# A change to a kernel

A Trainium2 kernel in raw Bass. Each change is traced through the code before it is run; then its result is given, and at the end why.

## The inputs

From the reference program:

~~~python
kernel_name = 'mk_prb_d1_jaxref_r8_7a434a'
_drawn_inputs = setup_inputs
def setup_inputs(seed: int=0):
    np.random.seed(seed)
    _w = jnp.asarray
    def _L0_attn_setup():
        import jax, jax.numpy as jnp
        import numpy as np
        B, N, D = (8, 128, 512)
        H = 8
        HEAD_DIM = D // H
        E = HEAD_DIM // H
        key = jax.random.key(seed)
        ks = jax.random.split(key, 7)
        s = 0.02
        return {'x': jax.random.normal(ks[0], (B, N, D), dtype=jnp.float32), 'Wqk_w': jax.random.normal(ks[1], (2 * HEAD_DIM, D), dtype=jnp.float32) * s, 'Wqk_b': jnp.zeros((2 * HEAD_DIM,), dtype=jnp.float32), 'Wv_w': jax.random.normal(ks[2], (HEAD_DIM, D), dtype=jnp.float32) * s, 'Wv_b': jnp.zeros((HEAD_DIM,), dtype=jnp.float32), 'Wo_w': jax.random.normal(ks[3], (D, HEAD_DIM), dtype=jnp.float32) * s, 'Wo_b': jnp.zeros((D,), dtype=jnp.float32)}
    _L0_attn_in = _L0_attn_setup()
    def _L0_ffn_setup():
        import jax, jax.numpy as jnp
        import numpy as np
        TOP_K = 2
        key = jax.random.key(seed)
        k0, k1, k2 = jax.random.split(key, 3)
        B, S, D, H, E = (4, 256, 512, 512, 8)
        sc = 1.0 / np.sqrt(D).astype(np.float32)
        x = jax.random.normal(k0, (B, S, D), dtype=jnp.float32)
        W_gate = jax.random.normal(k1, (D, E), dtype=jnp.float32) * sc
        b_gate = jnp.zeros((E,), dtype=jnp.float32)
        W_e = jax.random.normal(k2, (E, D, H), dtype=jnp.float32) * sc
        b_e = jnp.zeros((E, H), dtype=jnp.float32)
        return {'x': x, 'W_gate': W_gate, 'b_gate': b_gate, 'W_e': W_e, 'b_e': b_e}
    _L0_ffn_in = _L0_ffn_setup()
    _d = {'L0_attn_x': _L0_attn_in['x'], 'L0_attn_Wqk_w': _L0_attn_in['Wqk_w'], 'L0_attn_Wqk_b': _L0_attn_in['Wqk_b'], 'L0_attn_Wv_w': _L0_attn_in['Wv_w'], 'L0_attn_Wv_b': _L0_attn_in['Wv_b'], 'L0_attn_Wo_w': _L0_attn_in['Wo_w'], 'L0_attn_Wo_b': _L0_attn_in['Wo_b'], 'L0_ffn_W_gate': _L0_ffn_in['W_gate'], 'L0_ffn_b_gate': _L0_ffn_in['b_gate'], 'L0_ffn_W_e': _L0_ffn_in['W_e'], 'L0_ffn_b_e': _L0_ffn_in['b_e']}
    _x0 = _d['L0_attn_x']
    _d['L0_attn_x'] = jax.random.normal(jax.random.fold_in(jax.random.key(seed), 1), (4, 512, 512), dtype=_x0.dtype)
    del _x0
    return _d
def setup_inputs(seed=0):
    import zlib
    import numpy as np
    out = dict(_drawn_inputs(seed))
    spreads = {'L0_attn_Wqk_b': (0.0, 0.8),
     'L0_attn_Wv_b': (0.0, 0.8),
     'L0_attn_Wo_b': (0.0, 0.1),
     'L0_ffn_b_gate': (0.0, 0.1),
     'L0_ffn_b_e': (0.0, 0.1)}
    factors = {'L0_attn_Wqk_w': 8.0, 'L0_attn_Wv_w': 8.0, 'L0_attn_Wo_w': 8.0}
    for name, (base, spread) in spreads.items():
        noise = np.random.default_rng([zlib.crc32(name.encode()), seed]).standard_normal(out[name].shape)
        drawn = base * np.exp(spread * noise) if base else spread * noise
        out[name] = jnp.asarray(drawn.astype(out[name].dtype))
    for name, factor in factors.items():
        out[name] = (out[name] * factor).astype(out[name].dtype)
    return out
~~~

## The kernel

This version passes the check below. Parts that the changes do not touch are left out, as marked.

~~~python
from contextlib import ExitStack
import concourse.bass as bass
from concourse import mybir
F32 = mybir.dt.float32
F32R = mybir.dt.float32r
BF16 = mybir.dt.bfloat16
F16 = mybir.dt.float16
I32 = mybir.dt.int32
U32 = mybir.dt.uint32
ALU = mybir.AluOpType
ACT = mybir.ActivationFunctionType
AX = mybir.AxisListType
P = 128
B, N, D = 4, 512, 512
T = B * N
NT = T // P
KC = D // P
H, HE = 8, 8
HD = H * HE
G = 2
HG = H // G
NE, F = 8, 512
QT = N // P
NS = (2 * T + NE * (P - 1)) // P
NSE = NS + NS % 2
NF = 8
NC = 2 * NT
EPS = 1e-5
BY_128 = 1.5 * 2.0 ** 30
VC = HE + 1
V0 = 2 * HD
GC = V0 + H * VC
PW = GC + NE
RI = 6
RW = 5
RING = 3
GROUPS = ((0, 2), (2, 4), (4, 6), (6, 8), (8, 12), (12, 16))
RX = 14
XF = 12
LATE = 4
NW = 2 * LATE
SCALES_AT = {0: 4, 2: 5}
SPLIT_STEP = dict(zip((5, 7, 9, 11, 13, 15), range(NW - 2)))
W_STEP = {0: 0, 1: 1, 3: 2, 5: 3, 7: 4, 9: 5, 11: 6, 12: 7}
LATE_STEP = {13: (LATE,), 14: (LATE + 1,), 15: (LATE + 2, LATE + 3)}
TOPS_AT = {8: (0,), **{i: (2 * i - 17, 2 * i - 16) for i in range(9, NT)}}
AFTER = NE - 1
K_LAY, Q_LAY = (0, 1, 1, 1), (0, 2, 0, 2)
FREE_0, FREE_1 = NT, 2 * NT
SCORES_AT = 5, 21
FIRST_UNIT_AT = NS - 2
assert SCORES_AT[0] + H * QT // 2 <= SCORES_AT[1] and SCORES_AT[1] + H * QT // 2 <= FIRST_UNIT_AT
TURNED_AT = {(0, 1): ("max", 1, 1), (0, 5): ("k", 3, 0), (0, 7): ("q", 3, 0), (1, 0): ("max", 2, 0), (1, 1): ("k", 3, 1), (1, 4): ("q", 3, 1), (2, 0): ("max", 2, 1), (2, 7): ("max", 3, 0), (3, 3): ("max", 3, 1)}
OUT_AT = (("o", 1), ("turn", 3), ("out", 5), ("out", 5), ("out", 7), ("out", 7))
LAST_OUT_AT = (("o", 2), ("turn", 3), ("out", 4), ("out", 4), ("out", 6), ("out", 7))
TURNS_AT = {18: ("k", 1), 20: ("q", 1), 32: ("k", 2), 34: ("q", 2)}
SCORES_IN = (0, 0, 2, 2, 2, 2, 1, 2, 1, 2, 1, 0, 1, 1, 2, 1, 2, 0, 2, 0, 1, 2, 0, 2, 1, 1, 1, 1, 2, 0, 1, 1, 1, 2, 2, 0, 2, 1, 2, 2, 2, 1, 1, 1, 0, 2, 0, 2, 1, 2, 1, 2, 0, 0, 0, 0, 0, 0, 0, 0, 0, 0, 0, 0)
FREE_AT = {e: (2 * T + (e + 1) * (P - 1)) // P for e in (3, 4, 5)}
BY_ROWS = [(b, g) for b in range(B - 1) for g in range(G)]
def attention_and_experts(nc, x, wqk, bqk, wv, bv, wo, bo, wg, bg, we, be, out):
    x_rows = x.rearrange("b n d -> (b n) d")
    out_rows = out.rearrange("b n d -> (b n) d")
    xn_dram = nc.dram_tensor("xn_rows", (T, D), F32).ap()
    y_dram = nc.dram_tensor("expert_rows", (NS * P, F), F32).ap()
    ctx = ExitStack()
    with ctx:
        def sb(name, shape, dt, where=ctx):
            return where.enter_context(nc.sbuf_tensor(name, shape, dt))
        def sem(name):
            return ctx.enter_context(nc.semaphore(name))
        ident = sb("ident", [P, P], F32)
        ones = sb("ones", [P, P], BF16)
        const_era = ExitStack()
        before = sb("before", [P, P], BF16, const_era)
# ... lines 75 to 80 left out
        wo_hi = sb("wo_hi", [P, D], F32R)
        wo_lo = sb("wo_lo", [P, D], F32R)
# ... lines 83 to 140 left out
        res = sb("res", [P, 4, D], F32)
# ... lines 142 to 155 left out
        o_t = sb("o_t", [P, N], F32R)
        acc = sb("acc", [P, NT, D], F32)
# ... lines 158 to 162 left out
        ps_l = ctx.enter_context(nc.psum_tensor("ps_l", [P, 4, 512], F32))
        ps_r = ctx.enter_context(nc.psum_tensor("ps_r", [P, RING, 512], F32))
        ps_o = ctx.enter_context(nc.psum_tensor("ps_o", [P, 512], F32))
# ... lines 166 to 221 left out
        misc_filled = sem("misc_filled")
# ... lines 223 to 231 left out
        o_kept = sem("o_kept")
# ... lines 233 to 238 left out
        last_made = sem("last_made")
        res_out = [sem(f"res_out{s}") for s in range(4)]
        def first_values(b):
            return v_first[:, b - 1] if b else v_first_0[:]
        def second_values(b):
            return v_second[:, QT * (b - 1):QT * b] if b else v_second_0[:]
        def unit_jobs(b, u):
            jobs = [TURNED_AT[b, u]] if (b, u) in TURNED_AT else []
            parts = [0]
            for kind, at in (() if b == 0 else LAST_OUT_AT if b == B - 1 else OUT_AT):
                if at == u:
                    jobs.append((kind, b - 1, parts[0] if kind == "out" else 0))
                parts[0] += kind == "out"
            if (b, u) == (B - 1, 2 * HG - 2):
                jobs.append(("o", b, 0))
            return jobs
        def tile_jobs(n):
            if n in TURNS_AT:
                kind, b = TURNS_AT[n]
                return [(kind, b, g) for g in range(G)]
            return {14: [("max", 0, 0)], 22: [("max", 0, 1)], 30: [("max", 1, 0)],
                    FIRST_UNIT_AT: [("first", 0, j) for j in range(HG)]}.get(n, [])
        def batch_scores(b, first, count):
            return [("score", b, HG * (a // (HG * QT)) + a % HG, a // HG % QT) for a in range(first, first + count)]
        def tile_scores(n):
            for b in range(2):
                k = n - SCORES_AT[b]
                if 0 <= k < H * QT // 2 and k % 2 == 0:
                    return batch_scores(b, 2 * k, HG)
            return []
        def tile_maxima(n):
            for b in range(2):
                k = n - SCORES_AT[b]
                if 0 <= k < H * QT // 2:
                    return batch_scores(b, 2 * k, 2)
            return []
        def spread_scores():
            halves = [[] for t in range(2 * 2 * HG * B)]
            left = [("score", b, g * HG + j, i) for b in range(2, B) for g in range(G) for i in range(QT) for j in range(HG)]
            for t, count in enumerate(SCORES_IN):
                for _ in range(count):
                    taken = [item[2] % HG for item in halves[t]] + [2 * (t % 2), 2 * (t % 2) + 1]
                    item = [item for item in left if item[2] % HG not in taken][0]
                    left.remove(item)
                    halves[t].append(item)
            return halves
        half_scores = spread_scores()
        TAIL = ("o", 0), ("o", 1), ("turn", 0), ("out", 0), ("turn", 1), ("out", 1), ("out", 2), ("out", 3)
        LAST = 2 * HG * B - 1
        query_halves = [slice(N // 2 * part, N // 2 * (part + 1)) for part in range(2)]
        ring = [("k", 0, 0), ("k", 0, 1), ("q", 0, 0), ("q", 0, 1)]
        for n in range(NS):
            ring += tile_scores(n) + tile_jobs(n)
        for b in range(B):
            for u in range(2 * HG):
                t = 2 * (2 * HG * b + u)
                ring += half_scores[t] + unit_jobs(b, u) + half_scores[t + 1]
        in_tiles = 4 + sum(len(tile_scores(n) + tile_jobs(n)) for n in range(NS))
        last_jobs = [job for u in range(HG, 2 * HG) for job in unit_jobs(B - 1, u)]
        in_bank = {item: n % (RING + 1) if n < in_tiles else (n - in_tiles) % RING for n, item in enumerate(ring)}
        in_bank |= {job: n % (RING - 1) for n, job in enumerate(last_jobs)}
        user_before = {item: [other for other in ring[:n] if in_bank[other] == in_bank[item]][-1:] for n, item in enumerate(ring)}
        KEPT = ("k", "q", "max", "turn", "first")
# ... lines 302 to 306 left out
        def ring_bank(item):
            return ps_r[:, in_bank[item], :] if in_bank[item] < RING else ps_o[:]
        def wait_kept(eng, item):
            if item[0] in KEPT:
                eng.wait_ge(freed_by_act, act_no[item] + 1)
            else:
                eng.wait_ge(freed_by_dve, dve_no[item] + 1)
        def wait_bank(eng, item):
            for other in user_before[item]:
                wait_kept(eng, other)
        def wait_moved(eng, b, g):
            eng.wait_ge(max_moved, 16 * 2 * QT * (G * b + g + 1))
        def wait_filled(eng, job):
            eng.wait_ge(misc_filled, misc_no[job] + 1)
        def wait_tail(eng, kind, part):
            eng.wait_ge(misc_filled, len(misc_no) + TAIL.index((kind, part)) + 1)
        first_half_2 = ps_r[:, in_bank[ring[0]], 0:D // 2]
        def logit_pair(half):
            return (ps_t, ps_y)[half]
        def last_sums(part):
            return (ps_o[:], ps_r[:, RING - 1, :])[part]
        def tail_bank(i):
            return (ps_l[:, 2, :], ps_r[:, 2, :], ps_o[:], ps_l[:, 3, :])[i]
        def v_columns(ap):
            return ap[:, :, V0:GC].rearrange("p c (h e) -> p c h e", e=VC)
        ramp_ps, lower_ps = ps_t[:, 0, 0:NSE], ps_t[:, 0, NE * NE:2 * NE * NE].rearrange("p (e f) -> p e f", e=NE)
        pairs_ps, tokens_ps = ps_t[:, 0, P:2 * P], ps_t[:, 0, 3 * P + 2 * NC:3 * P + 3 * NC]
        ramp_pairs = pairs_ps.bitcast(F16).rearrange("p (c k) -> p c k", k=2)
        token_pairs = tokens_ps[:, 0:NC // 2].bitcast(F16).rearrange("p (j k) -> p j k", k=2)
        place = ps_t[:, 0, 2 * P:2 * P + NT * NE].rearrange("p (i e) -> p i e", e=NE)
        slot_f = ps_t[:, 0, 3 * P:3 * P + NC].rearrange("p (r i) -> p r i", r=2)
        assert NSE <= NE * NE and 2 * NE * NE <= P and NT * NE <= P and T <= 2 ** 11 and (NT - 2) % 2 == 0
        slot_t = ps_t[:, 0, 3 * P + NC:3 * P + 2 * NC].rearrange("p (r i) -> p r i", r=2)
        wp_ps = ps_r[:, 0:2, :].rearrange("p a (c n) -> p (a c) n", c=2)[:, :, 0:3 * HD]
        def x_buf(i):
            at = i % RX
            if at < RI:
                return row_in[:, at, :]
            return w_split[:, NE - 1, (at - RI) // KC, (at - RI) % KC, :].bitcast(F32)
        def x_landed(eng, i):
            eng.wait_ge(x_in[i % RX], 16 * (i // RX + 1))
# ... lines 348 to 354 left out
        def by_columns(w):
            return w[:].rearrange("k (p c) -> k c p", c=KC)
        def weight_buf(n):
            return w_split[:, NE - 2, 0, n, :].bitcast(F32)
        def norm_group(i):
            return [first <= i < end for first, end in GROUPS].index(True)
        def lay_out(eng, step, steps, b, which):
            s, first, hi_at, lo_at, laid = ((0, 0.0, (2, 10), 18, q_laid[b]) if which == "q" else
                                            (1, 1.0, (2, 18), 10, k_laid[b]))
            exact = proj[:, QT * b:QT * (b + 1), 0:2 * HD].rearrange("p i (h e s) -> p i h e s", e=HE, s=2)[:, :, :, :, s]
            heads = lay[(Q_LAY if which == "q" else K_LAY)[b]][:].rearrange("p i (h c) -> p i h c", c=32)
            for at in hi_at:
                eng.tensor_copy(heads[:, :, :, at:at + HE].bitcast(F32R), exact).then_inc(step, 1)
            eng.memset(heads[:, :, :, 0:2], first).then_inc(step, 1)
            steps[0] += 3
            eng.wait_ge(step, steps[0])
            eng.tensor_tensor(heads[:, :, :, lo_at:lo_at + HE], exact, heads[:, :, :, hi_at[0]:hi_at[0] + HE],
                              ALU.subtract).then_inc(laid, 1)
        block = ctx.enter_context(nc.Block())
        @block.sync
        def _(sp):
            def load_x(i):
                if i >= RX:
                    sp.wait_ge(xn_made, i - RX + 1)
                sp.dma_start(x_buf(i), x_rows[i * P:(i + 1) * P, :]).then_inc(x_in[i % RX], 16)
            def load_w(c):
                if c >= RW:
                    sp.wait_ge(w_hi_made, c - RW + 1)
                e, half = divmod(c, 2)
                src = we[e].rearrange("(c p) h -> p c h", p=P)[:, 2 * half:2 * half + 2, :]
                sp.dma_start(w_split[:, e, 1, 2 * half:2 * half + 2, :].bitcast(F32), src).then_inc(w_in[c % RW], 16)
            def load_late(e):
                if e == NE - 1:
                    sp.wait_ge(xn_made, RX)
                sp.dma_start(w_split[:, e, 1, :, :].bitcast(F32), we[e].rearrange("(c p) h -> p c h", p=P)).then_inc(late_in[e - LATE], 16)
            for i in range(XF):
                load_x(i)
            for i in range(NT):
                sp.wait_ge(xn_made, i + 1)
                sp.dma_start(xn_dram[i * P:(i + 1) * P, :], row_mid[:, i % 4, :]).then_inc(xn_out[i % 4], 16)
                if i + XF < NT:
                    load_x(i + XF)
# ... lines 397 to 400 left out
            def load_bias_e(k):
                es = slice(NE // 2 * k, NE // 2 * (k + 1))
                sp.dma_start(bias_e[:, es, :], be[es, :].rearrange("(a e) h -> a e h", a=1).to_broadcast([P, NE // 2, F])).then_inc(bias_e_in[k], 16)
            sp.wait_ge(projected, NT)
            sp.wait_ge(proj_kept, NT)
            load_bias_e(0)
            sp.wait_ge(rows_turned, 2)
            load_bias_e(1)
            def move_max(b, g):
                if (b, g) != (0, 0):
                    sp.wait_ge(max_moved, 16 * 2 * QT * (G * b + g))
                wait_kept(sp, ("max", b, g))
                for s in range(2):
                    for i in range(QT):
                        rows = slice((s * QT + i) * HG, (s * QT + i + 1) * HG)
                        sp.dma_start(q_t[b][s:P:32, g, i * P:(i + 1) * P].bitcast(F32), max_rows[rows, g, :].bitcast(F32)).then_inc(max_moved, 16)
            def load_acc(i):
                sp.dma_start(acc[:, i, :], x_rows[i * P:(i + 1) * P, :]).then_inc(acc_in[i], 16)
            MOVES_AT = {15: (0, 0), 23: (0, 1), 31: (1, 0)}
            ACC_AT = {FREE_AT[3] - 1: range(0, 7), FREE_AT[4] - 1: range(7, 15), FREE_AT[5] - 1: range(15, NT)}
            for n in range(NS):
                sp.wait_ge(y_done, n + 1)
                sp.dma_start(y_dram[n * P:(n + 1) * P, :], row_mid[:, n % 4, :]).then_inc(y_out[n % 4], 16)
                if n in MOVES_AT:
                    move_max(*MOVES_AT[n])
                for i in ACC_AT.get(n, ()):
                    load_acc(i)
            def store(i):
                if i < NT - QT:
                    wait_kept(sp, ("out", i // QT, i % QT))
                elif i < NT - 1:
                    sp.wait_ge(res_made, i - (NT - QT) + 1)
                else:
                    sp.wait_ge(last_made, 1)
                sp.dma_start(out_rows[i * P:(i + 1) * P, :], res[:, i % 4, :]).then_inc(res_out[i % 4], 16)
            move_max(1, 1)
            move_max(2, 0)
            for i in range(NT):
                if i == QT:
                    move_max(2, 1)
                store(i)
            for s in range(4):
                sp.wait_ge(res_out[s], 16 * NT // 4)
        @block.gpsimd
        def _(pool):
            steps = [0]
            def link(ins):
                steps[0] += 1
                ins.then_inc(pool_step, 1)
                pool.wait_ge(pool_step, steps[0])
            link(pool.memset(ident[:], 0.0))
            pool.affine_select(out=ident[:], in_=ident[:], compare_op=ALU.not_equal, fill=1.0, base=0,
                               pattern=[[-1, P]], channel_multiplier=1).then_inc(consts_ready, 1)
            pool.memset(eps_t[:], EPS).then_inc(consts_ready, 1)
            link(pool.memset(ones[:], 1.0))
            pool.affine_select(out=before[:], in_=ones[:], compare_op=ALU.is_gt, fill=0.0, base=0,
                               pattern=[[1, P]], channel_multiplier=-1).then_inc(consts_ready, 1)
            link(pool.iota(ramp_i[:], pattern=[[1, P]], base=0, channel_multiplier=0))
# ... lines 459 to 463 left out
            def root(g):
                ts = slice(*GROUPS[g])
                pool.wait_ge(var_ready, g + 1)
                link(pool.tensor_scalar(small[:, 0, ts], mv[:, ts, 1], EPS, None, ALU.add))
                pool.tensor_tensor(small[:, 2, ts], small[:, 0, ts], small[:, 4, ts], ALU.pow).then_inc(root_ready, 1)
            def pool_scales(g):
                ts = slice(*GROUPS[g])
                mean, d, r, a, s = mv[:, ts, 0], small[:, 0, ts], small[:, 2, ts], small[:, 1, ts], small[:, 3, ts]
                pool.wait_ge(var_ready, g + 1)
                link(pool.tensor_scalar(d, mv[:, ts, 1], EPS, None, ALU.add))
                link(pool.tensor_tensor(r, d, small[:, 4, ts], ALU.pow))
                link(pool.tensor_tensor(a, r, d, ALU.mult))
                link(pool.tensor_tensor(d, a, r, ALU.mult))
                link(pool.tensor_scalar(a, d, 0.5, -1.5, ALU.mult, ALU.add))
                link(pool.tensor_tensor(s, a, r, ALU.mult))
                pool.tensor_tensor(small[:, 6, ts], mean, s, ALU.mult).then_inc(norm_ready, 1)
                pool.tensor_scalar(small[:, 5, ts], s, -1.0, None, ALU.mult).then_inc(norm_ready, 1)
            def low_half(c):
                e, half = divmod(c, 2)
                pool.wait_ge(w_in[c % RW], 16 * (c // RW + 1))
                pool.wait_ge(w_hi_made, c + 1)
                cs = slice(2 * half, 2 * half + 2)
                pool.tensor_tensor(w_split[:, e, 1, cs, :], w_split[:, e, 1, cs, :].bitcast(F32), w_split[:, e, 0, cs, :].bitcast(F32),
                                   ALU.subtract).then_inc(w_lo_made, 1)
# ... lines 488 to 518 left out
            def gather(n):
                if n >= RI:
                    pool.wait_ge(rows_turned, n - RI + 1)
                pool.indirect_dma_start(row_in[:, n % RI, :], None, xn_dram,
                                        bass.IndirectOffsetOnAxis(ap=gather_i[:, n:n + 1], axis=0)).then_inc(rows_in[n % RI], 16)
# ... lines 524 to 529 left out
            def widen(b):
                tiles = slice(QT * b, QT * (b + 1))
                heads = proj[:, tiles, V0:GC].rearrange("p i (g j e) -> p i g j e", g=G, e=VC)
                pool.tensor_copy(first_values(b)[:, :, 0:VC], heads[:, 0, 0]).then_inc(values_wide, 1)
                pool.tensor_copy(second_values(b)[:, :, :, VC:2 * VC], heads[:, :, 1]).then_inc(values_wide, 1)
# ... lines 535 to 567 left out
            def add_rows(i, r):
                if r == 0:
                    pool.wait_ge(acc_in[i], 16)
                else:
                    pool.wait_ge(y_added[i], 16)
                pool.indirect_dma_start(acc[:, i, :], None, y_dram,
                                        bass.IndirectOffsetOnAxis(ap=slots_i[:, r, i:i + 1], axis=0),
                                        compute_op=ALU.add).then_inc(y_added[i], 16)
# ... lines 576 to 583 left out
        def _(act):
            def row(ap):
                return ap.rearrange("(a d) -> a d", a=1).to_broadcast([P, ap.shape[0]])
# ... lines 587 to 591 left out
            def one(ap):
                return ap.rearrange("(a d) -> a d", a=1)
# ... lines 594 to 597 left out
            def split_w(c):
                e, half = divmod(c, 2)
                if c < NW:
                    act.wait_ge(w_in[c % RW], 16 * (c // RW + 1))
                else:
                    act.wait_ge(late_in[e - LATE], 16)
                act.activation(w_split[:, e, 0, 2 * half:2 * half + 2, :], w_split[:, e, 1, 2 * half:2 * half + 2, :].bitcast(F32),
                               ACT.Copy).then_inc(w_hi_made, 1)
            def hi(i):
                act.wait_ge(turned, i + 1)
                if i >= 2:
                    act.wait_ge(projected, i - 1)
                act.activation(t_hi[:, i % 2, :], ps_t[:, i % 2, :], ACT.Copy).then_inc(hi_made, 1)
            def projection_halves():
                act.wait_ge(weights_turned, 1)
                act.activation(wp_hi[:, :, 0:V0], wp_ps[:, :, 0:V0], ACT.Copy).then_inc(weights_split, 1)
                act.activation(v_columns(wp_hi[:])[:, :, :, 0:HE], wp_ps[:, :, V0:3 * HD].rearrange("p c (h e) -> p c h e", e=HE),
                               ACT.Copy).then_inc(weights_split, 1)
            for i in range(NT):
                act.wait_ge(norm_ready, 2 * (norm_group(i) + 1))
# ... lines 618 to 625 left out
                if i == 1:
                    act.wait_ge(gate_turned, 1)
                    act.activation(wp_hi[:, :, GC:PW], gate_t, ACT.Copy).then_inc(weights_split, 1)
                if i >= 1:
                    hi(i - 1)
                if i == 1:
                    act.wait_ge(bias_spread, 1)
                    act.activation(bias_p[:], bias_ps, ACT.Copy).then_inc(bias_kept, 1)
                if i == 2:
                    act.dma_start(bias_o[:], row(bo)).then_inc(bias_o_in, 16)
# ... lines 636 to 640 left out
            act.wait_ge(pairs_ready, 2)
            act.activation(ramp_ps, ramp[:, 0:NSE], ACT.Copy).then_inc(ramp_ready, 1)
            act.activation(pairs_ps, ramp_2[:].rearrange("p c k -> p (c k)").bitcast(F32), ACT.Copy).then_inc(ramp_ready, 1)
            act.activation(tokens_ps[:, 0:NC // 2], token_2[:].rearrange("p r i -> p (r i)").bitcast(F32), ACT.Copy).then_inc(ramp_ready, 1)
            act.activation(lower_ps, lower[:], ACT.Copy).then_inc(ramp_ready, 1)
            for c in range(NW - 2, NW):
                split_w(c)
            act.wait_ge(bias_o_in, 16)
            act.activation(bias_o[:], bias_o[:], ACT.Copy, scale=0.5).then_inc(half_bias, 1)
            act.wait_ge(wo_turned, 1)
            act.activation(by_columns(wo_hi), wo_ps, ACT.Copy).then_inc(wo_split, 1)
            for c in range(NW, NW + 4):
                split_w(c)
            def rows_high(n):
                if n == 0:
                    act.wait_ge(half_turned, 1)
                    act.activation(t_hi[:, 0, 0:D // 2], ps_t[:, 0, 0:D // 2], ACT.Copy).then_inc(half_hi, 1)
                    act.wait_ge(rows_turned, 1)
                    act.activation(t_hi[:, 0, D // 2:D], first_half_2, ACT.Copy).then_inc(rows_hi, 1)
                    return
                act.wait_ge(rows_turned, n + 1)
                if n >= 2:
                    act.wait_ge(y_made, n - 1)
                act.activation(t_hi[:, n % 2, :], ps_t[:, n % 2, :], ACT.Copy).then_inc(rows_hi, 1)
            def relu(n):
                act.wait_ge(y_biased, n + 1)
                act.activation(row_mid[:, n % 4, :], row_mid[:, n % 4, :], ACT.Relu, scale=0.5).then_inc(y_relu, 1)
            def keep(kind, b, g):
# ... lines 669 to 680 left out
                elif kind == "max":
                    if b >= 1:
                        wait_moved(act, b - 1, g)
                    act.activation(max_rows[:, g, :], ring_bank(job)[0:2 * QT * HG, 0:P], ACT.Copy).then_inc(freed_by_act, 1)
                    return
                else:
                    if b >= 1:
                        wait_filled(act, ("out", b - 1, QT - 1))
                    dst = o_t[:]
                act.activation(dst, ring_bank(job), ACT.Copy).then_inc(freed_by_act, 1)
            def exponentials(n, half):
                act.wait_ge(logits_ready, 2 * n + half - 1)
                if n == 1:
                    act.wait_ge(y_made, NS)
                if half == 0 and n >= 2:
                    act.wait_ge(pv_done, n - 1)
                for cs in query_halves if (n, half) == (LAST, 1) else [slice(0, N)]:
                    act.activation(probs[:, n % 2, 2 * half:2 * half + 2, cs], logit_pair(half)[:, :, cs], ACT.Exp).then_inc(exp_done, 1)
            for job in ring[0:4]:
                keep(*job)
# ... lines 701 to 715 left out
            def keep_o(units):
                act.wait_ge(pv_done, units)
                b = (units - 1) // (2 * HG)
                if b >= 1:
                    wait_filled(act, ("o", b - 1, 0))
                act.activation(o_sum[:, 0, :], ps_o[:], ACT.Copy).then_inc(o_kept, 1)
            for b in range(B):
                for u in range(2 * HG):
# ... lines 724 to 726 left out
                            exponentials(n, half)
                        if half == 0:
                            for job in unit_jobs(b, u):
                                if job[0] in KEPT:
                                    keep(*job)
                    if (u == 0 and b >= 1) or (b, u) == (B - 1, HG):
                        keep_o(n)
            for part in range(2):
                act.wait_ge(pv_done, LAST + 1 + part)
                act.activation(o_sum[:, 1, query_halves[part]], last_sums(part)[:, query_halves[part]], ACT.Copy).then_inc(o_kept, 1)
            wait_filled(act, ("out", B - 2, QT - 1))
            for part in range(2):
                wait_tail(act, "turn", part)
                act.activation(o_t[:, query_halves[part]], ps_y[:, part, query_halves[part]], ACT.Copy).then_inc(o_kept, 1)
            act.wait_ge(res_out[(NT - 1) % 4], 16 * ((NT - 1) // 4))
            wait_tail(act, "out", QT - 1)
            act.activation(res[:, (NT - 1) % 4, :], tail_bank(QT - 1), ACT.Copy).then_inc(last_made, 1)
        @block.vector
        def _(dve):
            steps = [0]
            def link(ins):
                steps[0] += 1
                ins.then_inc(dve_step, 1)
                dve.wait_ge(dve_step, steps[0])
            def moments(i):
                x_landed(dve, i)
                link(dve.bn_stats(stats[:, i % 4, :], x_buf(i)))
                dve.bn_aggr(mv[:, i, :], stats[:, i % 4, :]).then_inc(dve_step, 1)
                steps[0] += 1
            def variance(g):
                ts = slice(*GROUPS[g])
                dve.wait_ge(dve_step, steps[0])
                dve.tensor_scalar(ps_o[:, ts], mv[:, ts, 1], EPS, None, ALU.add).then_inc(var_ready, 1)
            ENDS = {end - 1 for first, end in GROUPS[2:]}
            def later_moments(i):
                x_landed(dve, i)
                link(dve.bn_stats(stats[:, i % 4, :], x_buf(i)))
                dve.bn_aggr(mv[:, i, :], stats[:, i % 4, :]).then_inc(var_ready if i in ENDS else dve_step, 1)
                steps[0] += i not in ENDS
            def scales(g):
                ts = slice(*GROUPS[g])
                r, mean = small[:, 2, ts], mv[:, ts, 0]
                d, a, c, s = (ps_o[:, k * NT:(k + 1) * NT][:, ts] for k in range(4))
                dve.wait_ge(var_ready, g + 1)
                dve.wait_ge(root_ready, g + 1)
                link(dve.scalar_tensor_tensor(out=a, in0=r, scalar=-0.5, in1=d, op0=ALU.mult, op1=ALU.mult))
                link(dve.scalar_tensor_tensor(out=c, in0=r, scalar=1.0, in1=a, op0=ALU.mult, op1=ALU.mult))
                link(dve.scalar_tensor_tensor(out=s, in0=c, scalar=1.5, in1=r, op0=ALU.add, op1=ALU.mult))
                dve.scalar_tensor_tensor(out=small[:, 6, ts], in0=mean, scalar=-1.0, in1=s,
                                         op0=ALU.mult, op1=ALU.mult).then_inc(norm_ready, 1)
                dve.tensor_copy(small[:, 5, ts], s).then_inc(norm_ready, 1)
            def low(i):
                dve.wait_ge(hi_made, i + 1)
                if i >= 2:
                    dve.wait_ge(projected, i - 1)
                dve.tensor_tensor(t_lo[:, i % 2, :], ps_t[:, i % 2, :], t_hi[:, i % 2, :].bitcast(F32),
                                  ALU.subtract).then_inc(lo_made, 1)
            def keep_proj(i):
                dve.wait_ge(projected, i + 1)
                if i == 0:
                    dve.wait_ge(bias_kept, 1)
                dve.tensor_tensor(proj[:, i, :], ps_y[:, i % 2, 0:PW], bias_p[:], ALU.add).then_inc(proj_kept, 1)
            def top(i):
                dve.wait_ge(proj_kept, i + 1)
                logits = proj[:, i, GC:PW]
                link(dve.max(top_v[:, i, :], logits))
                dve.max_index(top_i[:, i, :], top_v[:, i, :], logits).then_inc(dve_step, 1)
                steps[0] += 1
# ... lines 795 to 822 left out
            def choose(first, end, chosen):
                ts = slice(first, end)
                dve.wait_ge(dve_step, steps[0])
                link(dve.tensor_copy(top_f[:, :, ts], top_i[:, ts, 0:2].rearrange("p i r -> p r i")))
                link(dve.tensor_tensor(pick[:, :, ts], ramp[:, 0:NE].unsqueeze(1).unsqueeze(1).to_broadcast([P, 2, end - first, NE]),
                                       top_f[:, :, ts].unsqueeze(3).to_broadcast([P, 2, end - first, NE]), ALU.is_equal))
                dve.tensor_reduce(chosen, pick[:, :, ts].rearrange("p r i e -> p i e r"), AX.X, ALU.max).then_inc(mask_ready, 1)
# ... lines 830 to 849 left out
            def tiles_hot(hot, first, end):
                return dve.tensor_tensor(hot[:], ramp_pairs[:, first:end, :].unsqueeze(1).to_broadcast([P, NC // 2, end - first, 2]),
                                         tiles.unsqueeze(2).to_broadcast([P, NC // 2, end - first, 2]), ALU.is_equal)
            def tokens_hot(val, hot, count):
                return dve.tensor_tensor(val[:], hot[:], token_pairs.unsqueeze(2).to_broadcast([P, NC // 2, count, 2]), ALU.mult)
# ... lines 855 to 875 left out
            def late_low(c):
                e, half = divmod(c, 2)
                dve.wait_ge(late_in[e - LATE], 16)
                dve.wait_ge(w_hi_made, c + 1)
                cs = slice(2 * half, 2 * half + 2)
                dve.tensor_tensor(w_split[:, e, 1, cs, :], w_split[:, e, 1, cs, :].bitcast(F32), w_split[:, e, 0, cs, :].bitcast(F32),
                                  ALU.subtract).then_inc(w_lo_made, 1)
            dve.wait_ge(wo_split, 1)
            dve.tensor_tensor(by_columns(wo_lo), wo_ps, by_columns(wo_hi).bitcast(F32), ALU.subtract).then_inc(wo_split, 1)
            dve.wait_ge(tokens_found, 2)
            dve.tensor_copy(gather_i[:, NF:NS], ps_y[:, 1, NF:NS]).then_inc(gather_ready, 1)
            def rows_low(n):
                if n == 0:
                    dve.wait_ge(half_hi, 1)
                    dve.tensor_tensor(t_lo[:, 0, 0:D // 2], ps_t[:, 0, 0:D // 2], t_hi[:, 0, 0:D // 2].bitcast(F32),
                                      ALU.subtract).then_inc(half_lo, 1)
                    dve.wait_ge(rows_hi, 1)
                    dve.tensor_tensor(t_lo[:, 0, D // 2:D], first_half_2, t_hi[:, 0, D // 2:D].bitcast(F32),
                                      ALU.subtract).then_inc(rows_lo, 1)
                    return
                dve.wait_ge(rows_hi, n + 1)
                dve.tensor_tensor(t_lo[:, n % 2, :], ps_t[:, n % 2, :], t_hi[:, n % 2, :].bitcast(F32),
                                  ALU.subtract).then_inc(rows_lo, 1)
            late_low(NW)
            dve.wait_ge(experts_known, 1)
            def maximum(item):
                kind, b, h, i = item
                dve.wait_ge(scores_ready, score_no[item] + 1)
                if b >= 2 and item == group_scores[b, 0][0]:
                    dve.wait_ge(max_laid, 2 * (b - 1))
                dve.tensor_reduce(row_max[:, b % 2, h, i:i + 1], ring_bank(item), AX.X, ALU.max).then_inc(freed_by_dve, 1)
# ... lines 907 to 941 left out
            def lay_sums(bank, ts):
                count = ts.stop - ts.start
                sums = bank.rearrange("p (i j c) -> p i j c", j=HG, c=32)[:, ts, :, 0:G * VC].rearrange("p i j (g e) -> p i j g e", g=G)
                exact = o_exact[:, ts].rearrange("p i (g j e) -> p i g j e", g=G, e=HE)
                link(dve.reciprocal(o_inv[:, ts], sums[:, :, :, :, HE]))
                link(dve.tensor_tensor(exact[:, :, 0], sums[:, :, :, 0, 0:HE],
                                       o_inv[:, ts, :, 0].unsqueeze(3).to_broadcast([P, count, HG, HE]), ALU.mult))
                return dve.tensor_tensor(exact[:, :, 1], sums[:, :, :, 1, 0:HE],
                                         o_inv[:, ts, :, 1].unsqueeze(3).to_broadcast([P, count, HG, HE]), ALU.mult)
            def lay_both(b):
                job = ("o", b, 0)
                wait_filled(dve, job)
                if b >= 1:
                    wait_filled(dve, ("turn", b - 1, 0))
                lay_sums(ring_bank(job), slice(0, QT)).then_inc(freed_by_dve, 1)
                wait_kept(dve, job)
                link(dve.tensor_copy(o_tok[:, :, 0:HD].bitcast(F32R), o_exact[:]))
                dve.tensor_tensor(o_tok[:, :, HD:2 * HD], o_exact[:], o_tok[:, :, 0:HD], ALU.subtract).then_inc(o_laid, 1)
            def lay_o(b, g):
# ... lines 961 to 963 left out
                if b >= 1 and g == 0:
                    wait_filled(dve, ("turn", b - 1, 0))
                link(dve.reciprocal(o_inv[:, :, :, 0], sums[:, :, :, HE]))
                cs = slice(g * HG * HE, (g + 1) * HG * HE)
# ... lines 968 to 971 left out
                dve.tensor_tensor(o_tok[:, :, HD + g * HG * HE:HD + (g + 1) * HG * HE], o_exact[:, :, cs],
                                  o_tok[:, :, cs], ALU.subtract).then_inc(o_laid, 1)
            def result(b, i):
                n = QT * b + i
                job = ("out", b, i)
                dve.wait_ge(y_added[n], 32)
                if n >= 4:
                    dve.wait_ge(res_out[n % 4], 16 * (n // 4))
                wait_filled(dve, job)
                dve.tensor_tensor(res[:, n % 4, :], ring_bank(job), acc[:, n, :], ALU.add).then_inc(freed_by_dve, 1)
            def serve(jobs):
                for kind, b, g in jobs:
                    if kind == "o":
                        if b < B - 1:
                            lay_both(b)
                        else:
                            lay_o(b, g)
                    elif kind == "out":
                        result(b, g)
# ... lines 991 to 999 left out
            def lay_half(piece):
                wait_tail(dve, "o", piece)
                tiles = range(QT // 2 * piece, QT // 2 * (piece + 1))
                ts = slice(tiles[0], tiles[-1] + 1)
                cs = slice(HG * HE, 2 * HG * HE)
                sums = ps_r[:, piece, :].rearrange("p (i j c) -> p i j c", j=HG, c=32)
                exact = o_exact[:, :, cs].rearrange("p i (j e) -> p i j e", e=HE)
                link(dve.reciprocal(o_inv[:, ts, :, 0], sums[:, ts, :, HE]))
                link(dve.tensor_tensor(exact[:, ts], sums[:, ts, :, 0:HE], o_inv[:, ts, :, 0].unsqueeze(3).to_broadcast([P, QT // 2, HG, HE]), ALU.mult))
                link(dve.tensor_copy(o_tok[:, ts, cs].bitcast(F32R), o_exact[:, ts, cs]))
                dve.tensor_tensor(o_tok[:, ts, HD + HG * HE:HD + 2 * HG * HE], o_exact[:, ts, cs], o_tok[:, ts, cs],
                                  ALU.subtract).then_inc(o_laid, 1)
            for piece in range(2):
                lay_half(piece)
            for i in range(QT - 1):
                n = QT * (B - 1) + i
                dve.wait_ge(y_added[n], 32)
                dve.wait_ge(res_out[n % 4], 16 * (n // 4))
                wait_tail(dve, "out", i)
                dve.tensor_tensor(res[:, n % 4, :], tail_bank(i), acc[:, n, :], ALU.add).then_inc(res_made, 1)
        @block.tensor
        def _(pe):
            def unread_ones(count):
                for _ in range(count):
                    pe.matmul(ps_r[:, 2, :], ones[:], ones[:].unsqueeze(1).to_broadcast([P, KC, P]), start=True, stop=True)
# ... lines 1025 to 1037 left out
            pe.wait_ge(sums_ready, 4)
            pe.matmul(bias_ps, one_row, bias_row, start=True, stop=True).then_inc(bias_spread, 1)
            def turn(i):
                pe.wait_ge(xn_made, i + 1)
                if i >= 2:
                    pe.wait_ge(lo_made, i - 1)
                for c in range(KC):
                    mm = pe.transpose(ps_t[:, i % 2, c * P:(c + 1) * P], row_mid[:, i % 4, c * P:(c + 1) * P], ident[:])
                mm.then_inc(turned, 1)
# ... lines 1047 to 1068 left out
            def fill(kind, b, g):
# ... lines 1070 to 1085 left out
                elif kind == "o":
                    pe.wait_ge(o_kept, b + 1)
                    for i in range(QT):
                        mm = pe.transpose(bank[:, i * P:(i + 1) * P], o_sum[:, 0, i * P:(i + 1) * P], ident[:])
# ... lines 1090 to 1093 left out
                else:
                    wait_kept(pe, ("turn", b, 0))
                    ts = slice(g * P, (g + 1) * P)
                    pe.matmul(bank, o_t[:, ts], wo_hi[:], start=True, stop=False)
                    mm = pe.matmul(bank, o_t[:, ts], wo_lo[:], start=False, stop=True)
                mm.then_inc(misc_filled, 1)
            def scores(item):
                kind, b, h, i = item
                g, rows = h // HG, slice(32 * (h % HG), 32 * (h % HG) + 32)
                if item == group_scores[b, g][0]:
                    wait_kept(pe, ("k", b, g))
                    wait_kept(pe, ("q", b, g))
                wait_bank(pe, item)
                pe.matmul(ring_bank(item), q_t[b][rows, g, i * P:(i + 1) * P], k_t[b][rows, g, :], start=True, stop=True).then_inc(scores_ready, 1)
            def first_logits(job):
                rows = slice(32 * job[2], 32 * job[2] + 32)
                wait_moved(pe, 0, 0)
                wait_bank(pe, job)
                pe.matmul(ring_bank(job), k_t[0][rows, 0, 0:P], q_t[0][rows, 0, :], start=True, stop=True).then_inc(misc_filled, 1)
            def logits(b, u, half):
                g, kt = divmod(u, QT)
# ... lines 1115 to 1131 left out
            def values(b, u):
# ... lines 1133 to 1140 left out
                elif u == 0 or (b, u) == (B - 1, HG):
                    pe.wait_ge(o_kept, b + u // HG)
                both = b < B - 1
                if u == 0 and both:
                    pe.wait_ge(values_wide, 2 * (b + 3 if b else 2))
                by_halves = (b, g) == (B - 1, G - 1)
                if by_halves and kt == 0:
                    wait_kept(pe, [item for item in ring if in_bank[item] == RING - 1][-1])
                for part, cs in enumerate(query_halves if by_halves else [slice(0, N)]):
                    if n == LAST and part == 1:
                        pe.wait_ge(exp_done, 2 * n + 1)
                    for j in range(HG):
                        values_of = proj[:, QT * b + kt, V0 + (g * HG + j) * VC:V0 + (g * HG + j + 1) * VC]
                        if both and g == 1:
                            values_of = second_values(b)[:, kt, j, :]
                        elif both and kt == 0:
                            values_of = first_values(b)[:, j, :]
                        rows = slice(32 * j, 32 * j + (2 * VC if both and (g == 1 or kt == 0) else VC))
                        mm = pe.matmul(last_sums(part)[rows, cs], values_of, probs[:, n % 2, j, cs],
                                       start=(u == 0 if both else kt == 0), stop=(u == 2 * HG - 1 if both else kt == QT - 1))
                    if n == LAST or cs.stop == N:
                        mm.then_inc(pv_done, 1)
            def last_rows(part):
                pe.wait_ge(y_added[NT - 1], 32)
                pe.wait_ge(exp_done, 2 * LAST - 1)
                cs = query_halves[part]
                pe.matmul(tail_bank(QT - 1)[:, cs], ident[:], acc[:, NT - 1, cs], start=(part == 0), stop=False)
            def unread(count, columns=D, bank=ps_r[:, 2, :]):
                for _ in range(count):
                    pe.matmul(bank[:, 0:columns], ones[:], ones[:].unsqueeze(1).to_broadcast([P, columns // P, P]), start=True, stop=True)
            pe.wait_ge(wo_doubled, 1)
            pe.wait_ge(lo_made, NT)
            for c in range(KC):
                mm = pe.transpose(ps_t[:, 1, c * P:(c + 1) * P], weight_buf(2)[:, c * P:(c + 1) * P], ident[:])
            mm.then_inc(wo_turned, 1)
            pe.wait_ge(mask_ready, 2)
            counts = ps_y[:, 0, 0:(NT + 1) * NE].rearrange("p (i e) -> p i e", e=NE)
            last = NT - 1
            pe.matmul(counts[:, :, :], before[:], mask[:, :, :], start=True, stop=False)
            for i in range(last):
                behind = NT - i
                pe.matmul(counts[:, i + 1:NT + 1, :], ones[:], mask[:, i:i + 1, :].to_broadcast([P, behind, NE]), start=False, stop=False)
            unread(2)
            pe.wait_ge(mask_ready, 3)
            pe.matmul(counts[:, last, :], before[:], mask_last[:, 0, :], start=False, stop=False)
            mm = pe.matmul(counts[:, NT, :], ones[:], mask_last[:, 0, :], start=False, stop=True)
            mm.then_inc(counted, 1)
# ... lines 1188 to 1191 left out
            def list_tokens(hot, first, end):
                for c in range(NC):
                    g, r, k = c // 4, c // 2 % 2, c % 2
                    if first == 0 and c % 4 == 0:
                        pe.wait_ge(hot_ready, g + 1)
                    j = r * NT // 2 + g
                    mm = pe.matmul(ps_y[:, 1, first:end], hot_row[:, j, :, k], hot[:, j, :, k], start=(c == 0), stop=(c == NC - 1))
                mm.then_inc(tokens_found, 1)
# ... lines 1200 to 1280 left out
            for kind, part in TAIL:
                if kind == "o":
                    pe.wait_ge(o_kept, B + 1 + part)
                    pe.wait_ge(freed_by_act, len(act_no))
                    pe.wait_ge(freed_by_dve, len(dve_no))
                    for i in range(QT // 2 * part, QT // 2 * (part + 1)):
                        mm = pe.transpose(ps_r[:, part, i * P:(i + 1) * P], o_sum[:, 1, i * P:(i + 1) * P], ident[:])
                    if part == 1:
                        mm.then_inc(misc_filled, 1)
                        last_rows(0)
                        continue
                elif kind == "turn":
                    pe.wait_ge(o_laid, B + 1 + part)
                    for i in range(QT // 2 * part, QT // 2 * (part + 1)):
                        mm = pe.transpose(ps_y[:, part, i * P:(i + 1) * P], o_tok[:, i, :], ident[:])
                    if part == 0:
                        mm.then_inc(misc_filled, 1)
                        last_rows(1)
                        continue
                else:
                    pe.wait_ge(o_kept, B + 3 + part // 2)
                    ts = slice(part * P, (part + 1) * P)
                    pe.matmul(tail_bank(part), o_t[:, ts], wo_hi[:], start=(part < QT - 1), stop=False)
                    mm = pe.matmul(tail_bank(part), o_t[:, ts], wo_lo[:], start=False, stop=True)
                mm.then_inc(misc_filled, 1)
_INS = ['L0_attn_x', 'L0_attn_Wqk_w', 'L0_attn_Wqk_b', 'L0_attn_Wv_w', 'L0_attn_Wv_b', 'L0_attn_Wo_w', 'L0_attn_Wo_b',
        'L0_ffn_W_gate', 'L0_ffn_b_gate', 'L0_ffn_W_e', 'L0_ffn_b_e']
_OUTS = [((B, N, D), 'float32')]
def kernel(**inputs):
    import numpy as _np
    import concourse.bacc as _bacc
    from concourse import mybir as _mybir
    from concourse.bass_utils import run_bass_kernel_spmd as _run
    nc = _bacc.Bacc("TRN2", target_bir_lowering=False, num_devices=1)
    arrays, args = {}, []
    for name in _INS:
        a = _np.ascontiguousarray(inputs[name])
        arrays[f"in_{name}_dram"] = a
        args.append(nc.dram_tensor(f"in_{name}_dram", a.shape, _mybir.dt.from_np(a.dtype), kind="ExternalInput").ap())
    for i, (shape, dtype) in enumerate(_OUTS):
        dt = _mybir.dt.from_np(_np.dtype(dtype))
        args.append(nc.dram_tensor(f"out_{i}_dram", shape, dt, kind="ExternalOutput").ap())
# ... lines 1323 to 1326 left out
~~~

## The check

Each version is built for the chip and then run in the instruction-level simulator with its race detector on. The run must end, and the outputs must be finite and agree with the reference within bounds. A version can fail by a data race, a semaphore race, a deadlock, NaN or inf, wrong values, a read of memory that it has not written, or a refusal by the build. The simulator fills memory that was never written with NaN and refuses most reads of bytes that still belong to an earlier tile. The race detector takes semaphore waits and drains, with what follows from them, as order. Queue order serves between TensorE's matmuls and transposes, except in the row-tile case below; on another engine it does not order a compute instruction's write after an earlier compute instruction's read, whatever the distance. It also counts as data races, when nothing orders them, two engines on one PSUM bank and 32-partition quadrant, reads included; two matmuls from different row tiles of one tiling mode into one bank and quadrant; and two Pool instructions in which different Q7 cores both read or both write the same 16 partitions, the cores being counted from each operand's start partition. A wait on an engine's compute instruction covers its earlier compute instructions. Most reads of SBUF or PSUM bytes last written under another tensor's name are refused, padding included.

## Change 1, to the kernel above

~~~diff
--- before.py
+++ after.py
@@ -283,7 +283,7 @@
                     halves[t].append(item)
             return halves
         half_scores = spread_scores()
-        TAIL = ("o", 0), ("o", 1), ("turn", 0), ("out", 0), ("turn", 1), ("out", 1), ("out", 2), ("out", 3)
+        TAIL = ("o", 0), ("o", 1), ("turn", 0), ("out", 0), ("turn", 1), ("out", 1), ("out", 2), ("out", 3), ("out", 4)
         LAST = 2 * HG * B - 1
         query_halves = [slice(N // 2 * part, N // 2 * (part + 1)) for part in range(2)]
         ring = [("k", 0, 0), ("k", 0, 1), ("q", 0, 0), ("q", 0, 1)]
@@ -431,7 +431,11 @@
                 elif i < NT - 1:
                     sp.wait_ge(res_made, i - (NT - QT) + 1)
                 else:
-                    sp.wait_ge(last_made, 1)
+                    for part in range(2):
+                        sp.wait_ge(last_made, part + 1)
+                        cs = query_halves[part]
+                        sp.dma_start(out_rows[i * P:(i + 1) * P, cs], res[:, i % 4, cs]).then_inc(res_out[i % 4], 16)
+                    return
                 sp.dma_start(out_rows[i * P:(i + 1) * P, :], res[:, i % 4, :]).then_inc(res_out[i % 4], 16)
             move_max(1, 1)
             move_max(2, 0)
@@ -440,7 +444,7 @@
                     move_max(2, 1)
                 store(i)
             for s in range(4):
-                sp.wait_ge(res_out[s], 16 * NT // 4)
+                sp.wait_ge(res_out[s], 16 * (NT // 4 + (s == (NT - 1) % 4)))
         @block.gpsimd
         def _(pool):
             steps = [0]
@@ -739,8 +743,10 @@
                 wait_tail(act, "turn", part)
                 act.activation(o_t[:, query_halves[part]], ps_y[:, part, query_halves[part]], ACT.Copy).then_inc(o_kept, 1)
             act.wait_ge(res_out[(NT - 1) % 4], 16 * ((NT - 1) // 4))
-            wait_tail(act, "out", QT - 1)
-            act.activation(res[:, (NT - 1) % 4, :], tail_bank(QT - 1), ACT.Copy).then_inc(last_made, 1)
+            for part in range(2):
+                cs = query_halves[part]
+                wait_tail(act, "out", QT - 1 + part)
+                act.activation(res[:, (NT - 1) % 4, cs], tail_bank(QT - 1)[:, cs], ACT.Copy).then_inc(last_made, 1)
         @block.vector
         def _(dve):
             steps = [0]
@@ -1297,10 +1303,15 @@
                         mm.then_inc(misc_filled, 1)
                         last_rows(1)
                         continue
+                elif part >= QT - 1:
+                    cs = query_halves[part - QT + 1]
+                    pe.wait_ge(o_kept, B + 4)
+                    pe.matmul(tail_bank(QT - 1)[:, cs], o_t[:, N - P:N], wo_hi[:, cs], start=False, stop=False)
+                    mm = pe.matmul(tail_bank(QT - 1)[:, cs], o_t[:, N - P:N], wo_lo[:, cs], start=False, stop=(part == QT))
                 else:
                     pe.wait_ge(o_kept, B + 3 + part // 2)
                     ts = slice(part * P, (part + 1) * P)
-                    pe.matmul(tail_bank(part), o_t[:, ts], wo_hi[:], start=(part < QT - 1), stop=False)
+                    pe.matmul(tail_bank(part), o_t[:, ts], wo_hi[:], start=True, stop=False)
                     mm = pe.matmul(tail_bank(part), o_t[:, ts], wo_lo[:], start=False, stop=True)
                 mm.then_inc(misc_filled, 1)
 _INS = ['L0_attn_x', 'L0_attn_Wqk_w', 'L0_attn_Wqk_b', 'L0_attn_Wv_w', 'L0_attn_Wv_b', 'L0_attn_Wo_w', 'L0_attn_Wo_b',
~~~

### Trace

1. Hunks in order.
- `TAIL` gains `("out", 4)`, so the tuple has nine entries; it is the index source of `wait_tail` and the loop list of the tensor tail.
- `store(15)` becomes two DMAs on sync, of 256 columns each. Each follows a `last_made` wait (1, then 2), and both increment `res_out[3]`.
- The final sync wait becomes `16 * (NT // 4 + (s == (NT - 1) % 4))`.
- ScalarE's last copy becomes two copies of column halves of `tail_bank(3)` into `res[:, 3, cs]`, each after its own `wait_tail` and each adding 1 to `last_made`.
- The tensor tail gets a branch for `part >= QT - 1`: two matmuls per half into `tail_bank(3)[:, cs]`. The `else` branch now has `start=True`.

2. `TAIL` numbering. The entries keep indices 0 to 7, and `("out", 4)` has index 8. `wait_tail` waits for `len(misc_no) + index + 1`. Each tail entry increments `misc_filled` once: the "o" part 1 and "turn" part 0 cases increment before their `continue`, and the others reach the last line. With M = `len(misc_no)`, `("out", 3)` makes the value M+8 and `("out", 4)` M+9. The earlier waits keep their numbers, so nothing shifts.

3. Which branch does each "out" part take? QT is 4. In the `if/elif` chain "o" and "turn" are tested first, so only "out" entries arrive at `elif part >= QT - 1`. Parts 0, 1 and 2 go to `else`, where the old `start=(part < QT - 1)` was already true. Parts 3 and 4 go to the new branch. `query_halves[part - QT + 1]` gives index 0 (columns 0:256) for part 3 and index 1 (256:512) for part 4. The bank is `tail_bank(QT - 1)` = `ps_l[:, 3, :]` both times, so index 4 of the four-entry tuple is never asked for.

4. Does the accumulation still work? `last_rows(0)` writes columns 0:256 with `start=True`, which clears the written bits of the whole bank. `last_rows(1)` writes 256:512 with `start=False`, where the bits are clear, so it overwrites and sets them. The new matmuls all have `start=False` and add `o_t.T @ wo_hi` and `o_t.T @ wo_lo` on top. The parts 0 to 2 that start groups use `ps_l` bank 2, `ps_r` bank 2 and `ps_o`, which are other banks, so their clears do not touch bank 3. The sums are those of the old code, column by column. The flag `stop=(part == QT)` is False for the first half, and the Trainium skill's PSUM page says that `last_mm` has no observable effect on hardware, so values on the chip do not depend on it.

5. Are `o_t` and `o_kept` in order? `N - P:N` is 384:512, which is `ts` for part 3. `keep_o` runs for (1,0), (2,0), (3,0) and (3,4), which makes 4 = B. The two `o_sum` copies reach B+2, and the two `o_t` copies reach B+3 and B+4. The second `o_t` copy writes 256:512, so `o_kept >= B + 4` covers the columns read. The old expression gave B + 3 + 1 as well.

6. Operands. `wo_hi[:, cs]` and `wo_lo[:, cs]` are F32R slices of 256 columns, and the output is 256 fp32 in one bank. The ScalarE copies read fp32 PSUM and write fp32 SBUF. The DMAs move [128, 256] slices on both sides with matching shapes. All are legal for their engines.

7. `res` and `last_made`. The wait `res_out[3] >= 48` still stands before both copies, and stores 3, 7 and 11 make exactly 48. The copies write disjoint halves of `res[:, 3, :]`. The first DMA starts after `last_made` 1 and reads only 0:256, so the second copy, writing 256:512, does not meet it. The second DMA follows `last_made` 2.

8. `res_out[3]` totals. Tiles 3, 7 and 11 give 48, and the two halves of tile 15 add 32, so 80. The final wait for s = 3 is 16 × 5 = 80, and the others are 64. Two DMAs share this semaphore in flight, where the DMA page warns that a partial count says nothing about which DMA landed. The only wait past 48 asks for the full 80, which no mixture short of both can meet. The suspicion closes there.

9. Now the bank itself. TensorE issues for part 3 two matmuls into `ps_l[:, 3, 0:256]`, the second with `then_inc(misc_filled, 1)`, making M+8. For part 4 it issues `pe.wait_ge(o_kept, B + 4)`, already met by part 3's same wait, and then two matmuls into `ps_l[:, 3, 256:512]`, followed by M+9. ScalarE waits `wait_tail(act, "out", 3)`, which is M+8, and then reads `tail_bank(3)[:, 0:256]`.
Is ScalarE's first read ordered against TensorE's second pair? For the read to follow that pair ScalarE would have to wait for M+9, but it does so only before its second copy. For the pair to follow the read, TensorE would have to wait for `last_made` 1, and only sync waits on `last_made`. The one TensorE wait between the halves is on `o_kept`, which was raised before. So there is no order in either direction.

10. Does it count, since the columns are disjoint? Both accesses span partitions 0 to 127 of one 2 KiB bank: bank 3 of `ps_l` with `[P, 4, 512]` F32 holds exactly 512 fp32 per partition. All four quadrants are shared. The Trainium skill's PSUM page says the hazard is per bank and quadrant and not per address, with TensorE writes against ScalarE reads at disjoint columns raising `PSUM_COLLISION`. The check names two engines on one bank and quadrant a data race. In time the overlap is direct too: part 4's matmuls are queued right behind part 3's, exactly when ScalarE is released.

11. The old code had one `wait_tail` on the last matmul of the bank and one copy after it, so no TensorE write could follow the read. In the tail, do other half-wise reads do the same? The `o_t` copies read `ps_y[:, part, ...]`, a different bank for each part, so that pattern stays separate; the new one does not. The vector reads of `tail_bank(0..2)` are on other banks than bank 3.

12. Weighing. Numbering, `o_kept`, `res` and the final count close. The fault found is the unordered pair of ScalarE's first-half read and TensorE's second-half matmuls in `ps_l` bank 3; it depends on no unseen line, because the waits on both sides are printed. It does not rest on an unlucky schedule, since the detector goes by order. No deadlock is seen: every awaited value is reached. The forecast is a data race on a PSUM bank.

Verdict before the run: it fails with a data race (chance of passing: 4 in 100).

### Result

The version failed with a data race.

~~~text
PsumBankConflict: PSUM bank conflict (core 0): Activation READ(ps_l) and the earlier PE WRITE(ps_l) both use PSUM bank 3, partitions 0-31, and nothing orders them: the earlier instruction is PE instruction #1568 and engine Activation is only synchronized with PE instructions through #1566.
Prior Instruction I-7481 :  PE Matmult out=[dt.float32@ps_l_set+1792:[[2048, 128], [1, 256]]] in=[dt.float32r@wo_lo_set+256:[[512, 128], [1, 256]], dt.float32r@o_t_set+384:[[512, 128], [1, 128]]] start_tensor_calc=False stop_tensor_calc=True tile_size=(128, 128) tile_position=(0, 0)  update:S[misc_filled]++1
Current Instruction I-1498 : ACT Activation wait:S[misc_filled]>=55 out=[dt.float32@res_set+1536:[[2048, 128], [1, 256]]] in=[dt.float32@ps_l_set+1536:[[2048, 128], [1, 256]], 0, 1, 0] func=ActivationFunctionType.Copy  update:S[last_made]++1
~~~

## Trying a fix

Step 9 found this pair and step 10 its bank. Activation's wait for `misc_filled` 55 (M+8) reaches PE #1566; #1568, part 4's `wo_lo` matmul at `ps_l` offset 1792, follows. The second half needs its own bank: `ps_r` bank 0, free once `o_laid` reaches B+1, keeps the halves independent.

~~~diff
--- before.py
+++ after.py
@@ -328,4 +328,6 @@
         def tail_bank(i):
             return (ps_l[:, 2, :], ps_r[:, 2, :], ps_o[:], ps_l[:, 3, :])[i]
+        def last_half(part):
+            return (tail_bank(QT - 1), ps_r[:, 0, :])[part][:, query_halves[part]]
         def v_columns(ap):
             return ap[:, :, V0:GC].rearrange("p c (h e) -> p c h e", e=VC)
@@ -747,5 +749,5 @@
                 cs = query_halves[part]
                 wait_tail(act, "out", QT - 1 + part)
-                act.activation(res[:, (NT - 1) % 4, cs], tail_bank(QT - 1)[:, cs], ACT.Copy).then_inc(last_made, 1)
+                act.activation(res[:, (NT - 1) % 4, cs], last_half(part), ACT.Copy).then_inc(last_made, 1)
         @block.vector
         def _(dve):
@@ -1171,5 +1173,5 @@
                 pe.wait_ge(exp_done, 2 * LAST - 1)
                 cs = query_halves[part]
-                pe.matmul(tail_bank(QT - 1)[:, cs], ident[:], acc[:, NT - 1, cs], start=(part == 0), stop=False)
+                pe.matmul(last_half(part), ident[:], acc[:, NT - 1, cs], start=True, stop=False)
             def unread(count, columns=D, bank=ps_r[:, 2, :]):
                 for _ in range(count):
@@ -1307,6 +1309,6 @@
                     cs = query_halves[part - QT + 1]
                     pe.wait_ge(o_kept, B + 4)
-                    pe.matmul(tail_bank(QT - 1)[:, cs], o_t[:, N - P:N], wo_hi[:, cs], start=False, stop=False)
-                    mm = pe.matmul(tail_bank(QT - 1)[:, cs], o_t[:, N - P:N], wo_lo[:, cs], start=False, stop=(part == QT))
+                    pe.matmul(last_half(part - QT + 1), o_t[:, N - P:N], wo_hi[:, cs], start=False, stop=False)
+                    mm = pe.matmul(last_half(part - QT + 1), o_t[:, N - P:N], wo_lo[:, cs], start=False, stop=True)
                 else:
                     pe.wait_ge(o_kept, B + 3 + part // 2)
~~~

ScalarE reads the first half in `ps_l` bank 3 while part 4 writes `ps_r` bank 0. The new risk is that bank's earlier use: `lay_half(0)` reads it, but `last_rows(1)` follows the tensor wait for `o_laid` B+1, which covers those reads. Both halves now start with `start=True` in separate banks, so neither clears the other. No count or allocation changes. A left-out use of bank 0 remains a small risk. Chance of passing: 92 in 100.

The patched version passed the check.

The run confirms that with the second half in `ps_r` bank 0 the race is gone, and that no other fault shows; the patched version was not run on a chip. The patch cures the fault without a new wait: both halves, both stores and their overlap stay. It gives up only a PSUM bank that was idle by then. The second half's new `start=True` flag and the new bank were tested together, not apart; the first half already had that flag.

## Why change 1 failed

The rule that decides, from the check's statement and the Trainium skill's PSUM page, is that two engines' accesses that nothing orders conflict by bank and quadrant, whatever the columns. Before the change one `wait_tail` on the bank's last matmul stood before its one read, so no TensorE write could follow that read.

A chip would be exposed too: the PSUM page measured a TensorE write against a ScalarE read as `PSUM_COLLISION`, with wrong reads. Not run on a chip.

The trace in hindsight. Steps 9 and 10 decided it: step 9 found that the only TensorE wait between the halves was already met, and step 10 that both halves lie in one bank and all four quadrants. With the wait at 55, M is 47 in step 2's count. Recounted and holding: `o_kept` B + 4, `res_out[3]` 48 and 80, `TAIL` index 8. The patched version keeps the split stores, the tail numbering and the totals, and its pass supports the closures in steps 2 and 5 to 8. Step 11's remark that `ps_y` gives each part its own bank rests on the left-out lines that define `ps_y`; the finding that decided the verdict does not.

To carry over. When one PSUM result is split so that another engine reads the first part while TensorE fills the rest, check that the parts lie in different banks or in different 32-partition quadrants, or that a wait orders the read against the later matmuls. Disjoint columns of one bank and quadrant are not enough.
